# A change to a kernel

A Trainium2 kernel in Tile for eight cores. Each change is traced through the code before it is run; then its result is given, and at the end why.

## The inputs

From the reference program:

~~~python
kernel_name = 'mk_adj_resnorm_d1_adj_r2_7b90ea'
_drawn_inputs = setup_float32
def setup_float32(seed: int=0):
    np.random.seed(seed)
    _w = jnp.asarray
    def _rec_inputs():
        import jax
        import jax.numpy as jnp
        _gk = jax.random.key(0)
        x = -0.000929 + 1 * jax.random.normal(jax.random.fold_in(_gk, 1), (1354, 256), jnp.float32)
        _w = (1.0 + jnp.arange(1354, dtype=jnp.float32)) ** (-0.5)
        _w = _w / _w.mean()
        _pij = jnp.clip(0.0118168 * _w[:, None] * _w[None, :], 0.0, 1.0)
        _a = jax.random.uniform(jax.random.fold_in(_gk, 2), (1354, 1354)) < _pij
        _af = _a.astype(jnp.float32)
        _af = _af * jax.random.uniform(jax.random.fold_in(_gk, 3), (1354, 1354), jnp.float32, 0.05, 5.22011)
        adj = _af
        return (x, adj)
    x, adj = _rec_inputs()
    def _L0_gnn_setup():
        import jax, jax.numpy as jnp
        import numpy as np
        N = 1024
        HID = 256
        H = 8
        key = jax.random.key(0)
        ks = jax.random.split(key, 8)
        x = jax.random.normal(ks[0], (N, HID), dtype=jnp.float32)
        sp = jax.random.normal(ks[1], (N, N), dtype=jnp.float32)
        zero_mask = jax.random.uniform(ks[2], (N, N)) < 0.2
        spatial_encoding = jnp.where(zero_mask, 0.0, sp)
        edge_encoding = jax.random.normal(ks[3], (N, N), dtype=jnp.float32)
        s = 1.0 / np.sqrt(HID)
        Wq = jax.random.normal(ks[4], (HID, HID * H), dtype=jnp.float32) * s
        Wk = jax.random.normal(ks[5], (HID, HID * H), dtype=jnp.float32) * s
        Wv = jax.random.normal(ks[6], (HID, HID * H), dtype=jnp.float32) * s
        Wout = jax.random.normal(ks[7], (HID * H, HID), dtype=jnp.float32) * (1.0 / np.sqrt(HID * H))
        return {'x': x, 'spatial_encoding': spatial_encoding, 'edge_encoding': edge_encoding, 'Wq': Wq, 'Wk': Wk, 'Wv': Wv, 'Wout': Wout}
    _L0_gnn_all = _L0_gnn_setup()
    _L0_gnn_in = {k: v for k, v in _L0_gnn_all.items() if k in ('Wq', 'Wk', 'Wv', 'Wout')}
    del _L0_gnn_all
    return {'x': x, 'adj': adj, 'L0_gnn_Wq': _L0_gnn_in['Wq'], 'L0_gnn_Wk': _L0_gnn_in['Wk'], 'L0_gnn_Wv': _L0_gnn_in['Wv'], 'L0_gnn_Wout': _L0_gnn_in['Wout']}
def setup_float32(seed=0):
    import zlib
    import numpy as np
    out = dict(_drawn_inputs(seed))
    spreads = {}
    factors = {}
    for name, (base, spread) in spreads.items():
        noise = np.random.default_rng([zlib.crc32(name.encode()), seed]).standard_normal(out[name].shape)
        drawn = base * np.exp(spread * noise) if base else spread * noise
        out[name] = jnp.asarray(drawn.astype(out[name].dtype))
    for name, factor in factors.items():
        out[name] = (out[name] * factor).astype(out[name].dtype)
    return out
def setup_inputs():
    return {k: jnp.asarray(v).astype(jnp.bfloat16) for k, v in setup_float32(0).items()}
~~~

## The kernel

This version passes the check below.

~~~python
import concourse.bass as bass
from concourse import mybir
BF = mybir.dt.bfloat16
F32 = mybir.dt.float32
I32 = mybir.dt.int32
ALU = mybir.AluOpType
ACT = mybir.ActivationFunctionType
AX = mybir.AxisListType
ET = mybir.EngineType
N, D, H = 1354, 256, 8
GROUPS = [list(range(8))]
KP = [128] * 10 + [75]
B = 8
CHUNKS = [
    dict(nq=256, q0=0, piece=0, sub=0, group=0, t0=0),
    dict(nq=256, q0=256, piece=1, sub=0, group=0, t0=2),
    dict(nq=256, q0=512, piece=2, sub=0, group=1, t0=0),
    dict(nq=256, q0=768, piece=2, sub=1, group=1, t0=2),
    dict(nq=256, q0=1024, piece=3, sub=0, group=2, t0=0),
    dict(nq=74, q0=1280, piece=4, sub=0, group=3, t0=0),
]
OUT_GROUPS = [
    dict(nt=4, q0=0, tq=128),
    dict(nt=4, q0=512, tq=128),
    dict(nt=2, q0=1024, tq=128),
    dict(nt=1, q0=1280, tq=74),
]
PIECES = [(1, 32), (1, 32), (2, 32), (1, 32), (1, 11)]
def input_shard_spec():
    return {"L0_gnn_Wout": (("core_a", "core_b", "hbm"), None)}
def kernel(tc, ins, outs):
    nc = tc.nc
    x, adj = ins["x"], ins["adj"]
    w_in = {n[1]: ins["L0_gnn_W" + n[1]] for n in ("Wq", "Wk", "Wv")}
    wout = ins["L0_gnn_Wout"]
    out = outs[0]
    with (
        tc.manual_schedule(engines={ET.PE, ET.DVE, ET.Activation, ET.Pool, ET.SP}),
        tc.sbuf_pool(name="const", bufs=1) as cp,
        tc.sbuf_pool(name="work", bufs=3) as wp,
        tc.sbuf_pool(name="prob", bufs=6) as pp,
        tc.psum_pool(name="ps_s", bufs=3) as pss,
    ):
        every_e = [cp.tile([128, 8, a, 11, w], BF, name=f"every_e{i}") for i, (a, w) in enumerate(PIECES)]
        mine_e = [cp.tile([128, a, 11, w], BF, name=f"mine_e{i}") for i, (a, w) in enumerate(PIECES)]
        send_o = [cp.tile([128, g["nt"], D], BF, name=f"send_o{i}") for i, g in enumerate(OUT_GROUPS)]
        recv_o = [cp.tile([128, g["nt"], D], BF, name=f"recv_o{i}") for i, g in enumerate(OUT_GROUPS[:3])]
        recv_l = cp.tile([128, 8, D], BF, name="recv_l")
        every_y = [cp.tile([64, 8, D], BF, name=f"every_y{i}") for i in range(3)]
        y_sb = [cp.tile([128, D], BF, name=f"y{i}") for i in range(4)]
        shared = [t[:] for t in every_e + recv_o + [recv_l] + every_y]
        wt = {nm: cp.tile([128, 2, 2048], BF, name="w" + nm) for nm in "kqv"}
        wo = cp.tile([128, 2, D], BF, name="wo")
        def load_w(nm, p):
            nc.sync.dma_start(out=wt[nm][:, :, 512 * p:512 * (p + 1)],
                              in_=w_in[nm][:, 512 * p:512 * (p + 1)].rearrange("(k p) c -> p k c", p=128))
        load_w("k", 0)
        load_w("k", 1)
        pid = nc.partition_id()
        n0 = pid * 169 + pid // 4
        x_r = cp.tile([128, 2, D], BF, name="x_r")
        nc.scalar.dma_start(out=x_r[:, 0, :], in_=x[bass.ds(n0, 128), :])
        nc.scalar.dma_start(out=x_r[0:42, 1, :], in_=x[bass.ds(n0 + 128, 42), :])
        adj_a = cp.tile([128, 1408], BF, name="adj_a")
        adj_c = cp.tile([64, 1408], BF, name="adj_c")
        for a in range(4):
            nc.scalar.dma_start(out=adj_a[32 * a:32 * a + 32, 0:N], in_=adj[bass.ds(pid * 32 + 256 * a, 32), :])
        load_w("k", 2)
        load_w("k", 3)
        for p in range(4):
            load_w("q", p)
        for p in range(4):
            load_w("v", p)
        nc.sync.dma_start(out=wo[:], in_=wout[:, :].rearrange("(k p) c -> p k c", p=128))
        off = nc.s_assert_within(B - (pid % 4) * 2, 2, 8, skip_runtime_bounds_check_because="8 - 2 (pid % 4)")
        warm = cp.tile([128, 512], BF, name="warm")
        nc.vector.memset(warm[:], 0.0)
        nc.scalar.dma_start(out=adj_c[0:32, 0:N], in_=adj[bass.ds(pid * 32 + 1024, 32), :])
        nc.scalar.dma_start(out=adj_c[32:43, 0:N], in_=adj[bass.ds(pid * 9 + 1280, 11), :])
        nc.scalar.preload_act_table_set("natural_log_exp_and_others")
        ident = cp.tile([128, 128], BF, name="ident")
        nc.gpsimd.memset(ident[:], 0.0)
        nc.gpsimd.affine_select(out=ident[:], in_=ident[:], compare_op=ALU.not_equal, fill=1.0,
                                base=0, pattern=[[-1, 128]], channel_multiplier=1)
        nc.gpsimd.memset(adj_a[:, N:1408], 0.0)
        nc.gpsimd.memset(adj_c[:, N:1408], 0.0)
        eps = cp.tile([128, 1], F32, name="eps")
        nc.gpsimd.memset(eps[:], 1e-5)
        tr = {nm: cp.tile([128, 2, 1376], BF, name="t" + nm) for nm in "kqv"}
        vp = cp.tile([128, 11, 258], BF, name="vp")
        for nm in "kq":
            nc.gpsimd.memset(tr[nm][:, :, 1360:1376], 0.0)
        nc.gpsimd.memset(vp[:, :, 256:258], 1.0)
        nc.gpsimd.memset(vp[:, 10, 0:256], 0.0)
        sel = cp.tile([128, 2, 32], BF, name="sel")
        nc.gpsimd.memset(sel[:], 0.0)
        for t in range(2):
            for r in range(8):
                nc.gpsimd.affine_select(out=sel[:, t, 16 * t:16 * t + 16], in_=sel[:, t, 16 * t:16 * t + 16],
                                        compare_op=ALU.not_equal, fill=1.0, base=-16 * r, pattern=[[-1, 16]],
                                        channel_multiplier=1)
        x_own = cp.tile([32, 5, D], BF, name="x_own")
        for t in range(2):
            nc.sync.dma_start(
                out=x_own[16 * t:16 * t + 16, :, :],
                in_=x[0:1280, :].rearrange("(u t a) f -> t a u f", t=2, a=128)[t, bass.ds(pid * 16, 16)])
        x_last = cp.tile([74, D], BF, name="x_last")
        nc.sync.dma_start(out=x_last[:], in_=x[1280:1354, :])
        with tc.collective(replica_groups=GROUPS, shared_outs=shared, sems=13) as cc:
            sems = cc.sems
            def gather(dst, src, sem, pattern, whole=None):
                inc = cc.remote_dma_broadcast_einops(dst, src, remote_sem=sem, **{pattern[0]: pattern[1]})
                cc.wait_inc(sem, inc, acquire=[dst if whole is None else whole])
            steps = []
            for ci, c in enumerate(CHUNKS):
                per = 2 if c["nq"] == 256 else 4
                for k in range(0, 11, per):
                    steps.append((ci, list(range(k, min(11, k + per)))))
            po, pts = {}, {}
            nscored = [0]
            def scores_to(count):
                while nscored[0] < min(count, len(steps)):
                    scores(*steps[nscored[0]])
                    nscored[0] += 1
            def scores(ci, ks):
                c = CHUNKS[ci]
                nq, n, kp = c["nq"], len(ks), KP[ks[-1]]
                s = pss.tile([128, n, nq], F32, name="ps_st", tag="s")
                for j, k in enumerate(ks):
                    for d in range(2):
                        nc.tensor.matmul(s[0:KP[k], j, :], lhsT=tr["k"][:, d, B + 128 * k:B + 128 * k + KP[k]],
                                         rhs=tr["q"][:, d, B + c["q0"]:B + c["q0"] + nq], start=d == 0, stop=d == 1)
                es = pp.tile([128, 512], BF, name="es")
                pt = pp.tile([128, 512], BF, name="pt")
                ev = every_e[c["piece"]][:, :, c["sub"]]
                full = n if KP[ks[-1]] == 128 else n - 1
                for j0, j1, rows in ((0, full, 128), (full, n, kp)):
                    if j0 == j1:
                        continue
                    cols = slice(j0 * nq, j1 * nq)
                    nc.scalar.activation(out=es[0:rows, cols], in_=s[0:rows, j0:j1].rearrange("p k q -> p (k q)"),
                                         func=ACT.Exp, scale=1.0 / 16)
                    v3 = lambda t: t[0:rows, cols].rearrange("p (k q) -> p k q", q=nq)
                    e4 = ev[0:rows, :, ks[j0]:ks[j0] + j1 - j0, :].rearrange("p r k w -> p k r w")
                    parts = [(0, nq, e4)] if nq == 256 else [(0, 72, e4[:, :, :, 0:9]), (72, 74, e4[:, :, 7:8, 9:11])]
                    for a, b, e in parts:
                        split = lambda t: v3(t)[:, :, a:b].rearrange("p k (r w) -> p k r w", w=e.shape[-1])
                        nc.vector.tensor_tensor(out=split(pt), in0=split(es), in1=e, op=ALU.mult)
                pts[ci, ks[0]] = pt
            with (
                tc.psum_pool(name="ps_a", bufs=1) as psa,
                tc.psum_pool(name="ps_p", bufs=3) as psp,
            ):
                wps = psp.tile([128, 512], F32, name="ps_proj")
                for _ in range(8):
                    nc.tensor.matmul(wps[:], lhsT=warm[:, 0:128], rhs=warm[:], start=True, stop=True)
                xt = cp.tile([128, 2, 170], BF, name="xt")
                ps_x = pss.tile([128, 2, 170], BF, name="ps_x", tag="s")
                for d in range(2):
                    nc.tensor.transpose(out=ps_x[:, d, 0:128], in_=x_r[:, 0, 128 * d:128 * (d + 1)], identity=ident[:])
                    nc.tensor.transpose(out=ps_x[:, d, 128:170], in_=x_r[0:42, 1, 128 * d:128 * (d + 1)],
                                        identity=ident[0:42, 0:42])
                nc.vector.tensor_copy(out=xt[:], in_=ps_x[:])
                def evac(eng, dst, src):
                    if eng == "a":
                        nc.scalar.copy(out=dst, in_=src)
                    else:
                        nc.vector.tensor_copy(out=dst, in_=src)
                def project(nm, p, engs):
                    for d in range(2):
                        ps = psp.tile([128, 2, 256], F32, name="ps_proj")
                        for c in range(2):
                            col = (2 * p + c) * 256 + 128 * d
                            for kk in range(2):
                                nc.tensor.matmul(ps[:, c, 0:170], lhsT=wt[nm][:, kk, col:col + 128],
                                                 rhs=xt[:, kk, :], start=kk == 0, stop=kk == 1)
                        dst = tr[nm][:, d, bass.ds(off, 1360)].rearrange("p (n c) -> p c n", c=8)[:, 2 * p:2 * p + 2, :]
                        evac(engs[d], dst, ps[:, :, 0:170])
                amax = cp.tile([128, 2], F32, name="amax")
                nc.vector.memset(amax[:], 0.0)
                def mark_empty(j, a, rows):
                    nc.vector.tensor_reduce(out=amax[0:rows, j:j + 1], in_=a[0:rows, 0:N], axis=AX.X, op=ALU.max,
                                            apply_absolute_value=True)
                    nc.vector.tensor_scalar(out=a[0:rows, N:N + 1], in0=amax[0:rows, j:j + 1], scalar1=0.0, scalar2=None,
                                            op0=ALU.is_equal)
                ps_a = psa.tile([128, 11, 128], BF, name="ps_a")
                def prepare(i):
                    na, w = PIECES[i]
                    for a in range(na):
                        j = (0, 1, 2, 0, 0)[i] + a
                        src = ps_a[:, :, 32 * j:32 * j + 32] if i < 3 else (ps_c[:, :, 0:32] if i == 3 else ps_c[:, :, 32:43])
                        ee = wp.tile([128, 11, 32], BF, name="ee")
                        nc.scalar.activation(out=ee[:, :, 0:w], in_=src, func=ACT.Exp, scale=2.0)
                        nc.vector.scalar_tensor_tensor(out=mine_e[i][:, a], in0=src, scalar=0.0, in1=ee[:, :, 0:w],
                                                       op0=ALU.not_equal, op1=ALU.mult)
                    gather(every_e[i][:], mine_e[i][:], sems[i], ("repeat", "R p a k w -> S p R a k w"))
                project("k", 0, "aa")
                project("k", 1, "aa")
                mark_empty(0, adj_a, 128)
                for k in range(11):
                    nc.tensor.transpose(out=ps_a[:, k, :], in_=adj_a[:, 128 * k:128 * (k + 1)], identity=ident[:])
                project("k", 2, "ad")
                prepare(0)
                project("k", 3, "ad")
                nc.gpsimd.memset(tr["k"][:, :, B + N:B + N + 1], 0.0)
                prepare(1)
                mark_empty(1, adj_c, 43)
                project("q", 0, "aa")
                ps_c = pss.tile([128, 11, 64], BF, name="ps_c", tag="s")
                for k in range(11):
                    nc.tensor.transpose(out=ps_c[:, k, 0:43], in_=adj_c[0:43, 128 * k:128 * (k + 1)],
                                        identity=ident[0:43, 0:43])
                project("q", 1, "ad")
                project("q", 2, "ad")
                project("q", 3, "ad")
                scores_to(1)
                project("v", 0, "ad")
                prepare(2)
                project("v", 1, "da")
                scores_to(2)
                project("v", 2, "ad")
                prepare(3)
                prepare(4)
                project("v", 3, "ad")
                scores_to(3)
                for k in range(11):
                    kv = min(128, N - 128 * k)
                    ps = psp.tile([128, 2, 256], F32, name="ps_proj")
                    for d in range(2):
                        nc.tensor.matmul(ps[0:kv, 0, :], lhsT=tr["v"][:, d, B + 128 * k:B + 128 * k + kv], rhs=wo[:, d, :],
                                         start=d == 0, stop=d == 1)
                    evac("ad"[k % 2], vp[0:kv, k, 0:256], ps[0:kv, 0, :])
                    if k == 4:
                        scores_to(4)
            with (
                tc.psum_pool(name="ps_o", bufs=4, reuse_waits="tile") as pso,
                tc.psum_pool(name="ps_r", bufs=1, reuse_waits="tile") as psr,
            ):
                def values(ci, ks):
                    c = CHUNKS[ci]
                    g = OUT_GROUPS[c["group"]]
                    nq, tq = c["nq"], g["tq"]
                    pt = pts.pop((ci, ks[0]))
                    if ks[0] == 0:
                        po[ci] = [pso.tile([128, 512], F32, name="ps_ot") for t in range(nq // tq)]
                    for j, k in enumerate(ks):
                        for t, o in enumerate(po[ci]):
                            nc.tensor.matmul(o[0:tq, 0:257], lhsT=pt[0:KP[k], j * nq + tq * t:j * nq + tq * (t + 1)],
                                             rhs=vp[0:KP[k], k, 0:257], start=k == 0, stop=k == 10)
                rl = cp.tile([128, 11], F32, name="rl")
                nc.gpsimd.memset(rl[:], 1.0)
                def normalise(ci):
                    c = CHUNKS[ci]
                    gi = c["group"]
                    g = OUT_GROUPS[gi]
                    tq = g["tq"]
                    for t, o in enumerate(po.pop(ci)):
                        col = c["q0"] // 128 + t
                        rc = rl[0:tq, col:col + 1]
                        nc.vector.reciprocal(out=rc, in_=o[0:tq, 256:257])
                        dst = send_o[gi][0:tq, c["t0"] + t, :]
                        if t % 2:
                            nc.vector.tensor_scalar(out=dst, in0=o[0:tq, 0:256], scalar1=rc, scalar2=None, op0=ALU.mult)
                        else:
                            nc.scalar.activation(out=dst, in_=o[0:tq, 0:256], func=ACT.Copy, scale=rc)
                    if ci + 1 < len(CHUNKS) and CHUNKS[ci + 1]["group"] == gi:
                        return
                    if gi < 3:
                        gather(recv_o[gi][:], send_o[gi][:], sems[5 + gi], ("rearrange", "R (S p) t f -> S (R p) t f"))
                    else:
                        gather(recv_l[0:tq], send_o[gi][0:tq, 0, :], sems[5 + gi], ("repeat", "R p f -> S p R f"),
                               whole=recv_l[:])
                def layernorm(gi, r, rows):
                    st = wp.tile([128, 6], F32, name="st")
                    mv = wp.tile([128, 2], F32, name="mv")
                    nc.vector.bn_stats(out=st[0:rows], in_=r[0:rows, 0:256])
                    nc.vector.bn_aggr(out=mv[0:rows], in_=st[0:rows])
                    rs = wp.tile([128, 1], F32, name="rs")
                    nc.scalar.activation(out=rs[0:rows], in_=mv[0:rows, 1:2], func=ACT.Ln, bias=eps[0:rows])
                    nc.scalar.activation(out=rs[0:rows], in_=rs[0:rows], func=ACT.Exp, scale=-0.5)
                    nc.vector.tensor_scalar(out=y_sb[gi][0:rows], in0=r[0:rows, 0:256], scalar1=mv[0:rows, 0:1],
                                            scalar2=rs[0:rows], op0=ALU.subtract, op1=ALU.mult)
                def complete(gi):
                    g = OUT_GROUPS[gi]
                    nu = g["nt"] // 2
                    r = psr.tile([128, 512], F32, name="ps_rt")
                    for u in range(nu):
                        o = r[32 * u:32 * u + 32, 0:256]
                        nc.tensor.matmul(o, lhsT=ident[0:32, 0:32], rhs=x_own[:, g["q0"] // 256 + u, :], start=True, stop=False)
                        for t in range(2):
                            nc.tensor.matmul(o, lhsT=sel[:, t, :], rhs=recv_o[gi][:, 2 * u + t, :], start=False, stop=t == 1)
                    rows = 32 * nu
                    layernorm(gi, r, rows)
                    gather(every_y[gi][0:rows], y_sb[gi][0:rows], sems[9 + gi], ("repeat", "R p f -> S p R f"),
                           whole=every_y[gi][:])
                def store(gi):
                    g = OUT_GROUPS[gi]
                    for t in range(g["nt"]):
                        q0 = g["q0"] + 128 * t
                        (nc.scalar if gi == 2 and t else nc.sync).dma_start(
                            out=out[q0:q0 + 128, :].rearrange("(r p) f -> p r f", p=16),
                            in_=every_y[gi][16 * t:16 * t + 16, :, :])
                todo = {}
                for i, (ci, ks) in enumerate(steps):
                    scores_to(i + 3)
                    if i in todo:
                        todo.pop(i)()
                    values(ci, ks)
                    if ks[-1] == 10:
                        if ci < 5:
                            todo[i + 1] = lambda ci=ci: normalise(ci)
                        if ci in (1, 3):
                            todo[i + 6] = lambda gi=ci // 2: (complete(gi), store(gi))
                normalise(5)
                r3 = pss.tile([128, 512], F32, name="ps_r3", tag="s")
                o3 = r3[0:74, 0:256]
                nc.tensor.matmul(o3, lhsT=ident[0:74, 0:74], rhs=x_last[:], start=True, stop=False)
                complete(2)
                for r in range(8):
                    nc.tensor.matmul(o3, lhsT=ident[0:74, 0:74], rhs=recv_l[0:74, r, :], start=False, stop=r == 7)
                layernorm(3, r3, 74)
                store(2)
                nc.scalar.dma_start(out=out[1280:1354, :], in_=y_sb[3][0:74])
~~~

## The check

Each version is built for the chip and then run in the instruction-level simulator with its race detector on. The run must end, and the outputs must be finite and agree with the reference within bounds. A version can fail by a data race, a semaphore race, a deadlock, NaN or inf, wrong values, a read of memory that it has not written, or a refusal by the build. The simulator fills memory that was never written with NaN and refuses most reads of bytes that still belong to an earlier tile. Tile gives a tile its slot at its first write; tiles of one tag take their slots in the order in which the code first writes them, while other ready work may be reordered; a deadlock over slots is found when the kernel is built.

## Change 1, to the kernel above

~~~diff
--- before.py
+++ after.py
@@ -51,32 +51,31 @@
         shared = [t[:] for t in every_e + recv_o + [recv_l] + every_y]
         wt = {nm: cp.tile([128, 2, 2048], BF, name="w" + nm) for nm in "kqv"}
         wo = cp.tile([128, 2, D], BF, name="wo")
-        def load_w(nm, p):
-            nc.sync.dma_start(out=wt[nm][:, :, 512 * p:512 * (p + 1)],
-                              in_=w_in[nm][:, 512 * p:512 * (p + 1)].rearrange("(k p) c -> p k c", p=128))
+        def load_w(nm, p, n=1):
+            nc.sync.dma_start(out=wt[nm][:, :, 512 * p:512 * (p + n)],
+                              in_=w_in[nm][:, 512 * p:512 * (p + n)].rearrange("(k p) c -> p k c", p=128))
         load_w("k", 0)
-        load_w("k", 1)
         pid = nc.partition_id()
         n0 = pid * 169 + pid // 4
-        x_r = cp.tile([128, 2, D], BF, name="x_r")
-        nc.scalar.dma_start(out=x_r[:, 0, :], in_=x[bass.ds(n0, 128), :])
-        nc.scalar.dma_start(out=x_r[0:42, 1, :], in_=x[bass.ds(n0 + 128, 42), :])
+        x_r = cp.tile([85, 2, D], BF, name="x_r")
+        nc.scalar.dma_start(out=x_r[:], in_=x[bass.ds(n0, 170), :].rearrange("(a p) f -> p a f", a=2))
+        load_w("k", 1)
         adj_a = cp.tile([128, 1408], BF, name="adj_a")
         adj_c = cp.tile([64, 1408], BF, name="adj_c")
+        load_w("k", 2, 2)
+        load_w("v", 0)
         for a in range(4):
-            nc.scalar.dma_start(out=adj_a[32 * a:32 * a + 32, 0:N], in_=adj[bass.ds(pid * 32 + 256 * a, 32), :])
-        load_w("k", 2)
-        load_w("k", 3)
-        for p in range(4):
-            load_w("q", p)
-        for p in range(4):
-            load_w("v", p)
+            nc.sync.dma_start(out=adj_a[32 * a:32 * a + 32, 0:N], in_=adj[bass.ds(pid * 32 + 256 * a, 32), :])
+        load_w("v", 1)
+        load_w("v", 2, 2)
         nc.sync.dma_start(out=wo[:], in_=wout[:, :].rearrange("(k p) c -> p k c", p=128))
+        load_w("q", 0, 2)
+        nc.sync.dma_start(out=adj_c[0:32, 0:N], in_=adj[bass.ds(pid * 32 + 1024, 32), :])
+        nc.sync.dma_start(out=adj_c[32:43, 0:N], in_=adj[bass.ds(pid * 9 + 1280, 11), :])
+        load_w("q", 2, 2)
         off = nc.s_assert_within(B - (pid % 4) * 2, 2, 8, skip_runtime_bounds_check_because="8 - 2 (pid % 4)")
         warm = cp.tile([128, 512], BF, name="warm")
         nc.vector.memset(warm[:], 0.0)
-        nc.scalar.dma_start(out=adj_c[0:32, 0:N], in_=adj[bass.ds(pid * 32 + 1024, 32), :])
-        nc.scalar.dma_start(out=adj_c[32:43, 0:N], in_=adj[bass.ds(pid * 9 + 1280, 11), :])
         nc.scalar.preload_act_table_set("natural_log_exp_and_others")
         ident = cp.tile([128, 128], BF, name="ident")
         nc.gpsimd.memset(ident[:], 0.0)
@@ -155,12 +154,13 @@
                 for _ in range(8):
                     nc.tensor.matmul(wps[:], lhsT=warm[:, 0:128], rhs=warm[:], start=True, stop=True)
                 xt = cp.tile([128, 2, 170], BF, name="xt")
-                ps_x = pss.tile([128, 2, 170], BF, name="ps_x", tag="s")
+                ps_x = pss.tile([128, 2, 2, 86], BF, name="ps_x", tag="s")
                 for d in range(2):
-                    nc.tensor.transpose(out=ps_x[:, d, 0:128], in_=x_r[:, 0, 128 * d:128 * (d + 1)], identity=ident[:])
-                    nc.tensor.transpose(out=ps_x[:, d, 128:170], in_=x_r[0:42, 1, 128 * d:128 * (d + 1)],
-                                        identity=ident[0:42, 0:42])
-                nc.vector.tensor_copy(out=xt[:], in_=ps_x[:])
+                    for a in range(2):
+                        nc.tensor.transpose(out=ps_x[:, d, a, 0:85], in_=x_r[:, a, 128 * d:128 * (d + 1)],
+                                            identity=ident[0:85, 0:85])
+                nc.scalar.copy(out=xt[:, 0, :].rearrange("p (a n) -> p a n", a=2), in_=ps_x[:, 0, :, 0:85])
+                nc.vector.tensor_copy(out=xt[:, 1, :].rearrange("p (a n) -> p a n", a=2), in_=ps_x[:, 1, :, 0:85])
                 def evac(eng, dst, src):
                     if eng == "a":
                         nc.scalar.copy(out=dst, in_=src)
@@ -178,10 +178,24 @@
                         evac(engs[d], dst, ps[:, :, 0:170])
                 amax = cp.tile([128, 2], F32, name="amax")
                 nc.vector.memset(amax[:], 0.0)
+                fold = cp.tile([64, 677], BF, name="fold")
                 def mark_empty(j, a, rows):
-                    nc.vector.tensor_reduce(out=amax[0:rows, j:j + 1], in_=a[0:rows, 0:N], axis=AX.X, op=ALU.max,
-                                            apply_absolute_value=True)
-                    nc.vector.tensor_scalar(out=a[0:rows, N:N + 1], in0=amax[0:rows, j:j + 1], scalar1=0.0, scalar2=None,
+                    if j == 0:
+                        nc.vector.tensor_reduce(out=amax[0:rows, j:j + 1], in_=a[0:rows, 0:N], axis=AX.X, op=ALU.max,
+                                                apply_absolute_value=True)
+                        nc.vector.tensor_scalar(out=a[0:rows, N:N + 1], in0=amax[0:rows, j:j + 1], scalar1=0.0,
+                                                scalar2=None, op0=ALU.is_equal)
+                        return
+                    src, n = a, N
+                    while n > 1:
+                        h = n // 2
+                        dst = amax[0:rows, j:j + 1] if n == 2 else fold[0:rows, 0:h]
+                        if n % 2:
+                            nc.gpsimd.tensor_tensor(out=fold[0:rows, h - 1:h] if src is fold else a[0:rows, h - 1:h],
+                                                    in0=src[0:rows, h - 1:h], in1=src[0:rows, n - 1:n], op=ALU.abs_max)
+                        nc.gpsimd.tensor_tensor(out=dst, in0=src[0:rows, 0:h], in1=src[0:rows, h:2 * h], op=ALU.abs_max)
+                        src, n = fold, h
+                    nc.gpsimd.tensor_scalar(out=a[0:rows, N:N + 1], in0=amax[0:rows, j:j + 1], scalar1=0.0, scalar2=None,
                                             op0=ALU.is_equal)
                 ps_a = psa.tile([128, 11, 128], BF, name="ps_a")
                 def prepare(i):
@@ -194,35 +208,30 @@
                         nc.vector.scalar_tensor_tensor(out=mine_e[i][:, a], in0=src, scalar=0.0, in1=ee[:, :, 0:w],
                                                        op0=ALU.not_equal, op1=ALU.mult)
                     gather(every_e[i][:], mine_e[i][:], sems[i], ("repeat", "R p a k w -> S p R a k w"))
-                project("k", 0, "aa")
-                project("k", 1, "aa")
+                project("k", 0, "ad")
+                project("k", 1, "ad")
+                project("k", 2, "ad")
+                project("k", 3, "ad")
+                nc.gpsimd.memset(tr["k"][:, :, B + N:B + N + 1], 0.0)
+                project("v", 0, "ad")
                 mark_empty(0, adj_a, 128)
+                project("v", 1, "aa")
                 for k in range(11):
                     nc.tensor.transpose(out=ps_a[:, k, :], in_=adj_a[:, 128 * k:128 * (k + 1)], identity=ident[:])
-                project("k", 2, "ad")
+                project("v", 2, "ad")
                 prepare(0)
-                project("k", 3, "ad")
-                nc.gpsimd.memset(tr["k"][:, :, B + N:B + N + 1], 0.0)
+                project("v", 3, "ad")
                 prepare(1)
+                project("q", 0, "aa")
                 mark_empty(1, adj_c, 43)
-                project("q", 0, "aa")
+                project("q", 1, "ad")
                 ps_c = pss.tile([128, 11, 64], BF, name="ps_c", tag="s")
                 for k in range(11):
                     nc.tensor.transpose(out=ps_c[:, k, 0:43], in_=adj_c[0:43, 128 * k:128 * (k + 1)],
                                         identity=ident[0:43, 0:43])
-                project("q", 1, "ad")
                 project("q", 2, "ad")
+                prepare(2)
                 project("q", 3, "ad")
-                scores_to(1)
-                project("v", 0, "ad")
-                prepare(2)
-                project("v", 1, "da")
-                scores_to(2)
-                project("v", 2, "ad")
-                prepare(3)
-                prepare(4)
-                project("v", 3, "ad")
-                scores_to(3)
                 for k in range(11):
                     kv = min(128, N - 128 * k)
                     ps = psp.tile([128, 2, 256], F32, name="ps_proj")
@@ -230,8 +239,11 @@
                         nc.tensor.matmul(ps[0:kv, 0, :], lhsT=tr["v"][:, d, B + 128 * k:B + 128 * k + kv], rhs=wo[:, d, :],
                                          start=d == 0, stop=d == 1)
                     evac("ad"[k % 2], vp[0:kv, k, 0:256], ps[0:kv, 0, :])
-                    if k == 4:
-                        scores_to(4)
+                    if k in (6, 8, 10):
+                        scores_to(nscored[0] + 1)
+                    if k == 3:
+                        prepare(3)
+                        prepare(4)
             with (
                 tc.psum_pool(name="ps_o", bufs=4, reuse_waits="tile") as pso,
                 tc.psum_pool(name="ps_r", bufs=1, reuse_waits="tile") as psr,
@@ -273,26 +285,35 @@
                 def layernorm(gi, r, rows):
                     st = wp.tile([128, 6], F32, name="st")
                     mv = wp.tile([128, 2], F32, name="mv")
-                    nc.vector.bn_stats(out=st[0:rows], in_=r[0:rows, 0:256])
-                    nc.vector.bn_aggr(out=mv[0:rows], in_=st[0:rows])
                     rs = wp.tile([128, 1], F32, name="rs")
-                    nc.scalar.activation(out=rs[0:rows], in_=mv[0:rows, 1:2], func=ACT.Ln, bias=eps[0:rows])
-                    nc.scalar.activation(out=rs[0:rows], in_=rs[0:rows], func=ACT.Exp, scale=-0.5)
-                    nc.vector.tensor_scalar(out=y_sb[gi][0:rows], in0=r[0:rows, 0:256], scalar1=mv[0:rows, 0:1],
-                                            scalar2=rs[0:rows], op0=ALU.subtract, op1=ALU.mult)
+                    def stats():
+                        nc.vector.bn_stats(out=st[0:rows], in_=r[0:rows, 0:256])
+                        nc.vector.bn_aggr(out=mv[0:rows], in_=st[0:rows])
+                    def rstd():
+                        nc.scalar.activation(out=rs[0:rows], in_=mv[0:rows, 1:2], func=ACT.Ln, bias=eps[0:rows])
+                        nc.scalar.activation(out=rs[0:rows], in_=rs[0:rows], func=ACT.Exp, scale=-0.5)
+                    def scale():
+                        nc.vector.tensor_scalar(out=y_sb[gi][0:rows], in0=r[0:rows, 0:256], scalar1=mv[0:rows, 0:1],
+                                                scalar2=rs[0:rows], op0=ALU.subtract, op1=ALU.mult)
+                    return [stats, rstd, scale]
                 def complete(gi):
                     g = OUT_GROUPS[gi]
                     nu = g["nt"] // 2
+                    rows = 32 * nu
                     r = psr.tile([128, 512], F32, name="ps_rt")
-                    for u in range(nu):
-                        o = r[32 * u:32 * u + 32, 0:256]
-                        nc.tensor.matmul(o, lhsT=ident[0:32, 0:32], rhs=x_own[:, g["q0"] // 256 + u, :], start=True, stop=False)
-                        for t in range(2):
-                            nc.tensor.matmul(o, lhsT=sel[:, t, :], rhs=recv_o[gi][:, 2 * u + t, :], start=False, stop=t == 1)
-                    rows = 32 * nu
-                    layernorm(gi, r, rows)
-                    gather(every_y[gi][0:rows], y_sb[gi][0:rows], sems[9 + gi], ("repeat", "R p f -> S p R f"),
-                           whole=every_y[gi][:])
+                    def add():
+                        for u in range(nu):
+                            o = r[32 * u:32 * u + 32, 0:256]
+                            nc.tensor.matmul(o, lhsT=ident[0:32, 0:32], rhs=x_own[:, g["q0"] // 256 + u, :], start=True,
+                                             stop=False)
+                            for t in range(2):
+                                nc.tensor.matmul(o, lhsT=sel[:, t, :], rhs=recv_o[gi][:, 2 * u + t, :], start=False, stop=t == 1)
+                    def share():
+                        gather(every_y[gi][0:rows], y_sb[gi][0:rows], sems[9 + gi], ("repeat", "R p f -> S p R f"),
+                               whole=every_y[gi][:])
+                        store(gi)
+                    stats, rstd, scale = layernorm(gi, r, rows)
+                    return [add, stats, rstd, lambda: (scale(), share())]
                 def store(gi):
                     g = OUT_GROUPS[gi]
                     for t in range(g["nt"]):
@@ -303,21 +324,23 @@
                 todo = {}
                 for i, (ci, ks) in enumerate(steps):
                     scores_to(i + 3)
-                    if i in todo:
-                        todo.pop(i)()
+                    for f in todo.pop(i, []):
+                        f()
                     values(ci, ks)
                     if ks[-1] == 10:
                         if ci < 5:
-                            todo[i + 1] = lambda ci=ci: normalise(ci)
+                            todo.setdefault(i + 1, []).append(lambda ci=ci: normalise(ci))
                         if ci in (1, 3):
-                            todo[i + 6] = lambda gi=ci // 2: (complete(gi), store(gi))
+                            for j, f in enumerate(complete(ci // 2)):
+                                todo.setdefault(i + 6 + j, []).append(f)
                 normalise(5)
                 r3 = pss.tile([128, 512], F32, name="ps_r3", tag="s")
                 o3 = r3[0:74, 0:256]
                 nc.tensor.matmul(o3, lhsT=ident[0:74, 0:74], rhs=x_last[:], start=True, stop=False)
-                complete(2)
+                for f in complete(2):
+                    f()
                 for r in range(8):
                     nc.tensor.matmul(o3, lhsT=ident[0:74, 0:74], rhs=recv_l[0:74, r, :], start=False, stop=r == 7)
-                layernorm(3, r3, 74)
-                store(2)
+                for f in layernorm(3, r3, 74):
+                    f()
                 nc.scalar.dma_start(out=out[1280:1354, :], in_=y_sb[3][0:74])
~~~

### Trace

1. The diff, hunk by hunk.
 - Loads: `load_w` takes `n`. `x_r` becomes [85,2,D], filled by one DMA. The `adj_a` and `adj_c` loads move from the scalar to the sync queue. The weight order becomes k, v, q.
 - `ps_x` becomes [128,2,2,86] under tag "s". Four 85-column transposes fill it, and ACT and DVE evacuate half each.
 - `mark_empty(1, ...)` becomes a folding maximum on GpSimd through the new `fold` [64,677].
 - The projections go k, v, q. `prepare(2..4)` moves, and scores are first issued at k = 6, 8, 10 of the vp loop.
 - `layernorm` and `complete` return lists of closures. `store` moves into `share`.
 - `todo` holds lists, and the stages of `complete` land on i+6 to i+9.

2. x rows. `x[bass.ds(n0, 170), :].rearrange("(a p) f -> p a f", a=2)` puts row 85a+p at partition p, block a. For pid 7, n0 = 1183+1 = 1184 and 1184+170 = 1354, which is exactly N. The transposes write `ps_x[:, d, a, 0:85]`, and the copies place block a at xt columns 85a to 85a+84 through `"p (a n) -> p a n", a=2`. Column order is therefore still row order.

3. Does the odd count of 85 damage a neighbour? The Trainium skill's PSUM page says that a 2-byte transpose writes in 4-byte words and that an odd count zeroes the half-word after the last element. Starts are at multiples of 86 elements, 172 bytes, so they are word aligned. Slot 84 pairs with slot 85, which is padding that no copy reads (`0:85`). The tile takes 2·2·86·2 = 688 bytes, within one bank. The identity slice `ident[0:85, 0:85]` matches 85 input partitions.

4. Can the two evacuations collide? ACT reads `ps_x[:, 0, ...]` and DVE reads `ps_x[:, 1, ...]` from one bank and the same quadrants, and the PSUM page counts read against read as a collision. Both accesses are to one tile, and Tile's bank tracker serializes any same-bank pair of two engines within a tensor, so an ordering wait is generated between `nc.scalar.copy` and `nc.vector.tensor_copy`. The manual schedule fixes order; the kernel carries no hand semaphores for its other cross-engine accesses either, so the tracking is active.

5. Loads. `load_w("k", 2, 2)` covers 1024:2048. The calls for v are 0, 1, (2,2), and those for q are (0,2), (2,2), so all 2048 columns of each tensor are written. `adj_a` and `adj_c` DMAs write columns 0:N, disjoint from the GpSimd memsets of `N:1408`. Rows 0:43 of `adj_c` are filled by 32 and 11, and no later reader passes row 43. None of these DMAs waits on a computed value, so moving queues cannot form a cycle.

6. The fold by hand, starting from n=1354.
 - h=677: `fold[0:677]` takes a[0:677] against a[677:1354].
 - n=677, h=338: fold[337] absorbs fold[676], then 0:338 meets 338:676.
 - n=338, h=169. Then n=169, h=84: fold[83] absorbs fold[168], and 0:84 meets 84:168.
 - 84→42→21. At n=21, h=10: fold[9] absorbs fold[20].
 - 10→5. At n=5, h=2: fold[1] absorbs fold[4], and 0:2 meets 2:4.
 - n=2: `dst = amax[...]` takes fold[0] against fold[1]. n becomes 1 and the loop ends.
 No element is dropped. Each in-place output equals `in0` exactly and is disjoint from `in1`. An absolute maximum does not round, so the zero test is exact.

7. Is that chain ordered and legal on GpSimd? Every operation covers partitions 0:43, so no Q7 core reads partitions that another Q7 core wrote, and Tile adds the waits between the accesses that overlap. All operands are in SBUF, which GpSimd may touch. `amax` is cleared by `nc.vector.memset` earlier, and Tile tracks that write. Whether GpSimd accepts `abs_max` in `tensor_tensor` is a point on which the Trainium skill does not say; this is the chief remaining build risk. `fold` adds 1354 bytes per partition, which is small.

8. Projection order. `project("v", ...)` needs wt["v"] and xt only. `tr["v"]` is read from B to B+1353, after all four v calls. The memset of `tr["k"]` at B+N still follows `project("k", 3)`. Scores start at k=6 of the vp loop, after q 3, so tr["q"] is complete.

9. Tag "s" has three slots. First writes go ps_x, ps_c, s0, s1, s2. `ps_c` is last read in `prepare(4)` at k=3; s0 to s2 come at k=6, 8, 10. s0 can use the third slot, s1 that of ps_x, and s2 that of ps_c, whose readers are earlier in every queue. The following s tiles wait on earlier Exp reads. No slot cycle arises.

10. Could GpSimd's fold be stuck behind a collective wait? The engine that carries `wait_inc` is not printed. If it is Pool, `mark_empty(1)` sits behind the waits for pieces 0 and 1, and every core sends those pieces before its own fold, with inputs that do not use `adj_c`. Progress is kept. `prepare(3)` follows the fold on every core alike.

11. Score count. `scores_to(nscored[0] + 1)` runs three times, giving 3. At i=0, `scores_to(i + 3)` asks for 3, so it adds none; at i=1 it adds the fourth. Live pt tiles number about three of six. `ci` 0 uses every_e[0], gathered in `prepare(0)`.

12. The todo schedule. Chunks 0 to 4 have 6 steps and chunk 5 has 3 (k=0, 4, 8), so i runs 0 to 32. Chunk 1 ends at i=11: stages at 17, 18, 19, 20. Chunk 3 ends at 23: stages at 29, 30, 31, 32. Does the last stage fall off the end? 32 is the last index, and `todo.pop(i, [])` precedes `values`, so scale and share do run. `normalise` runs at 6, 12, 18, 24, 30. recv_o[0] is sent at 12 and read at 17; recv_o[1] is sent at 24 and read at 29.

13. Closures. `gi`, `r`, `rows`, `st`, `mv`, `rs` are locals of each call. `store` is defined before any closure runs. The tiles are made by tile() at i=11 but first written at 17 or later, in code order. `ps_rt` with bufs=1 is last read by `scale` at 20, before the next `add` at 29, and at 32 before `complete(2)`.

14. Collective order changes: `normalise(4)` (sems[7]) now precedes `share(1)` (sems[10]). Each gather has its own semaphore, and all cores follow the same order, with each send ahead of its own wait. In the tail, `store(2)` is inside `share`. r3 keeps its own bank while `complete(2)` uses `ps_rt`, so `start=True` there does not clear r3's bits. `layernorm(3, r3, 74)` runs all three closures before the final DMA.

15. No fault was followed to a failure. The riskiest new access is the pair of reads of ps_x by ACT and DVE, closed by the same-bank ordering within the tile; the schedule's last stage at i=32 is closed by the 33-step count. Acceptance of `abs_max` on GpSimd remains open. The forecast is a pass.

Verdict before the run: it passes the check (chance of passing: 84 in 100).

### Result

The version was refused by the build.

~~~text
AssertionError: tensor_tensor on nc.gpsimd: abs_max with in0 dt.bfloat16, in1 dt.bfloat16 and out dt.bfloat16 has no Pool-engine datapath: with a floating-point out the Pool engine runs only pow, or add, subtract and mult on floating-point inputs (neuron-cc: NCC_IBIR766 "the Pool engine only supports pow/add/subtract/mult for float TensorTensor", or NCC_IXCG966 / NCC_IXCG083 when in0 is a 32- or 64-bit integer); use nc.vector.tensor_tensor
~~~

## Trying a fix

The build refuses `abs_max` in `nc.gpsimd.tensor_tensor`: in0, in1 and out are all bfloat16, and with a floating-point out Pool runs only pow, add, subtract and mult. Step 7 left this acceptance open. In `mark_empty(1, adj_c, 43)`, n starts at 1354, which is even, so the first call met is the one with h = 677, from `adj_c` into `fold`. The odd-tail call added by the change has the same operator, and so has the last call, into the F32 `amax`. The repair needs a zero test made of operations that Pool has. One `mult` squares the row into `fold`, then `add` folds it. Squares are not negative, so nothing cancels. This keeps the fold on GpSimd; `nc.vector.tensor_tensor` would return it to the engine it left.

~~~diff
--- before.py
+++ after.py
@@ -179,5 +179,5 @@
                 amax = cp.tile([128, 2], F32, name="amax")
                 nc.vector.memset(amax[:], 0.0)
-                fold = cp.tile([64, 677], BF, name="fold")
+                fold = cp.tile([64, N], BF, name="fold")
                 def mark_empty(j, a, rows):
                     if j == 0:
@@ -187,13 +187,14 @@
                                                 scalar2=None, op0=ALU.is_equal)
                         return
-                    src, n = a, N
+                    nc.gpsimd.tensor_tensor(out=fold[0:rows, 0:N], in0=a[0:rows, 0:N], in1=a[0:rows, 0:N], op=ALU.mult)
+                    n = N
                     while n > 1:
                         h = n // 2
                         dst = amax[0:rows, j:j + 1] if n == 2 else fold[0:rows, 0:h]
                         if n % 2:
-                            nc.gpsimd.tensor_tensor(out=fold[0:rows, h - 1:h] if src is fold else a[0:rows, h - 1:h],
-                                                    in0=src[0:rows, h - 1:h], in1=src[0:rows, n - 1:n], op=ALU.abs_max)
-                        nc.gpsimd.tensor_tensor(out=dst, in0=src[0:rows, 0:h], in1=src[0:rows, h:2 * h], op=ALU.abs_max)
-                        src, n = fold, h
+                            nc.gpsimd.tensor_tensor(out=fold[0:rows, h - 1:h], in0=fold[0:rows, h - 1:h],
+                                                    in1=fold[0:rows, n - 1:n], op=ALU.add)
+                        nc.gpsimd.tensor_tensor(out=dst, in0=fold[0:rows, 0:h], in1=fold[0:rows, h:2 * h], op=ALU.add)
+                        n = h
                     nc.gpsimd.tensor_scalar(out=a[0:rows, N:N + 1], in0=amax[0:rows, j:j + 1], scalar1=0.0, scalar2=None,
                                             op0=ALU.is_equal)
~~~

Every Pool `tensor_tensor` now uses `mult` or `add` on floating-point inputs. Nonzero entries are at least 0.05, so their squares stay far above underflow, and rounded sums of nonnegative values are zero only for an empty row. `fold` grows from 1354 to 2708 bytes per partition, which fits. The remaining risk is a fault hidden behind the refusal, first of all `is_equal` in `nc.gpsimd.tensor_scalar`; the order of tiles and gathers is the smaller one. Chance of passing: 80 in 100.

The patched version passed the check.

The run confirms that Pool's `mult` and `add` build here, that `is_equal` in `nc.gpsimd.tensor_scalar` is accepted, and that the outputs agree; the patched version was not run on a chip. The patch cures the fault and keeps the fold on GpSimd. It gives up the exact absolute maximum: for other inputs, a nonzero entry small enough for its square to underflow would count as zero. It also adds one full-width pass and doubles `fold`.

## Why change 1 failed

The deciding rule comes from the message: whether GpSimd can run an elementwise instruction depends on its operator together with the dtypes of its operands, and a maximum of absolute values over floating-point data is not among the combinations that it runs. Before the change these rows were protected because `nc.vector.tensor_reduce` with `apply_absolute_value=True` took the maximum on the Vector engine, so no `tensor_tensor` on GpSimd was involved.

On a chip. The build refuses this version, so no program exists and nothing reaches a chip.

The trace in hindsight. Step 7 went wrong. It asked the right question, whether GpSimd accepts `abs_max` in `tensor_tensor`, and called it "the chief remaining build risk". It then left the question open, and step 15 forecast a pass with step 4's PSUM reads named as the riskiest access. The rest of step 7 tested ordering, memory and partitions, which say nothing about the operator.

The printed code gave a warning, though not the rule: the kernel before the change calls `nc.gpsimd` only for `memset` and `affine_select`, so this operator on this engine had no precedent.

Step 6's fold arithmetic holds, but it could not matter in a program that is never built. The patched version keeps the same halving with another operator, and its outputs agree. Step 10's worry about Pool being held by the waits for pieces 0 and 1 was empty, since `cc.wait_inc` by default executes nothing and holds no engine.

To carry over. When a change moves elementwise work to GpSimd, check each instruction's operator and dtypes against what that engine runs: for `tensor_tensor` with a floating-point output, the message allows only pow, or add, subtract and mult on floating-point inputs.
